# A change to a kernel

A Trainium2 kernel in raw Bass. Each change is traced through the code before it is run; then its result is given, and at the end why.

## The inputs

The reference program's inputs, by name, type and shape:

~~~text
L0_attn_inputs: float32 [1, 2048, 128]
L0_attn_Wq: float32 [128, 128]
L0_attn_bq: float32 [128]
L0_attn_Wk: float32 [128, 128]
L0_attn_bk: float32 [128]
L0_attn_Wv: float32 [128, 128]
L0_attn_bv: float32 [128]
L0_attn_Wo: float32 [128, 128]
L0_attn_bo: float32 [128]
L0_ffn_in_proj_w: float32 [384, 128]
L0_ffn_in_proj_b: float32 [384]
L0_ffn_out_proj_w: float32 [128, 128]
L0_ffn_out_proj_b: float32 [128]
L0_ffn_gate_w: float32 [8, 128]
L0_ffn_gate_b: float32 [8]
L0_ffn_expert_w: float32 [8, 128, 128]
L0_ffn_expert_b: float32 [8, 128]
L0_ffn_ln1_w: float32 [128]
L0_ffn_ln1_b: float32 [128]
L0_ffn_ln2_w: float32 [128]
L0_ffn_ln2_b: float32 [128]
L1_attn_norm_w: float32 [128]
L1_attn_in_proj_w: float32 [772, 128]
L1_attn_conv_w: float32 [512, 4]
L1_attn_conv_b: float32 [512]
L1_attn_dt_bias: float32 [4]
L1_attn_A_log: float32 [4]
L1_attn_D: float32 [4]
L1_attn_ssm_norm_w: float32 [256]
L1_attn_out_proj_w: float32 [128, 256]
L1_attn_post_norm_w: float32 [128]
L1_attn_gate_w: float32 [344, 128]
L1_attn_up_w: float32 [344, 128]
L1_attn_down_w: float32 [128, 344]
L1_ffn_gate_w: float32 [16, 128]
L1_ffn_expert_bias: float32 [16]
L1_ffn_w_gate: float32 [16, 128, 128]
L1_ffn_w_up: float32 [16, 128, 128]
L1_ffn_w_down: float32 [16, 128, 128]
L1_ffn_shared_gate_w: float32 [128, 128]
L1_ffn_shared_up_w: float32 [128, 128]
L1_ffn_shared_down_w: float32 [128, 128]
~~~

## The kernel

This version passes the check below. Parts that the changes do not touch are left out, as marked.

~~~python
from contextlib import ExitStack
import numpy as np
import concourse.bass as bass
from concourse import mybir
F32 = mybir.dt.float32
BF16 = mybir.dt.bfloat16
F32R = mybir.dt.float32r
I32 = mybir.dt.int32
ALU = mybir.AluOpType
ACT = mybir.ActivationFunctionType
AX_X = mybir.AxisListType.X
P = 128
S = 2048
E = 128
# ... lines 15 to 21 left out
NEG = -1.0e30
# ... lines 23 to 29 left out
DI = 2 * E
NS = 128
MH = 4
HD = DI // MH
CONV = 4
# ... lines 35 to 40 left out
for _name, _n in (("wq", E), ("wk", E), ("wv", E), ("wo", E),
                  ("fq", E), ("fk", E), ("fv", E), ("fo", E), ("fg", NE), ("fe", NE * E),
                  ("mxbc", DI + 2 * NS), ("mzdt", DI + MH), ("mo", 2 * E), ("mg", INTER), ("mu", INTER),
# ... lines 44 to 61 left out
for _name, _n in (("bv", E), ("bo", E), ("fbv", E), ("fbo", E), ("ln1w", E), ("ln1b", E), ("ln2w", E),
                  ("ln2b", E), ("fgb", NE), ("dtb", MH), ("alog", MH), ("dskip", MH), ("ebias", RE)):
# ... lines 64 to 68 left out
for _name, _n in (("ident", P), ("upto", P), ("after", P), ("ones", P),
# ... lines 70 to 83 left out
    def sb(self, ctx, name, shape, dt=F32, side=None):
        return ctx.enter_context(self.nc.sbuf_tensor(name, shape, dt, side=side))
# ... lines 86 to 93 left out
    def r(self, name):
        a, b = R_COLS[name]
        return self.R[:, a:b]
    def k(self, name):
        a, b = K_COLS[name]
        return self.K[:, a:b]
# ... lines 100 to 103 left out
def load_stage(g, aps):
# ... lines 105 to 108 left out
    with nc.Block() as block:
# ... lines 110 to 122 left out
        def _(act):
# ... lines 124 to 127 left out
            nc.scalar.copy(g.ident_r[:], g.k("ident")).then_inc(const_ready, 1)
            fill_spread(g, g.q_spread, Q_PARTS, const_ready)
def fill_spread(g, spread, which, done):
    heads = g.k("ident").rearrange("p (h d) -> p h d", d=D)
# ... lines 132 to 134 left out
def front_stage(g, pre, wq, wk, bq, bk, first, rope, tail=None, eps=1e-5):
    nc = g.nc
    with ExitStack() as ctx:
# ... lines 138 to 153 left out
        ps = ctx.enter_context(nc.psum_tensor(pre + "front_ps", [P, 8, 512], F32))
        S_ = lambda name: g.sem(pre + name)
        sel_clear, sel_in, v_ones = S_("k_spread_clear"), S_("k_spread_in"), S_("v_ones")
        xt_ps, xt_sb, xrt_ps, xrt_sb = S_("xt_ps"), S_("xt_sb"), S_("xrt_ps"), S_("xrt_sb")
        qk_ps, high_in, cut_done, low_in = S_("qk_ps"), S_("qk_high"), S_("qk_cut"), S_("qk_low")
        if rope:
            trig, cs_done, sw_left, sw_right, roped = S_("rope_tables"), S_("rope_cos"), S_("rope_left"), S_("rope_right"), S_("roped")
# ... lines 161 to 177 left out
        with nc.Block() as block:
# ... lines 179 to 206 left out
            def _(pe):
# ... lines 208 to 220 left out
                def turn_x(b):
# ... lines 222 to 224 left out
                    for i in range(4):
                        mm = pe.transpose(bank[:, P * i:P * i + P], g.X[:, 4 * b + i, :], g.k("ident"))
                    mm.then_inc(xt_ps, 1)
                def turn_r(b):
                    bank = open_slot(("r", b))
                    pe.wait_ge(roped, b + 1)
                    for i in range(4):
                        mm = pe.transpose(bank[:, P * i:P * i + P], XR[:, 4 * b + i, :], g.k("ident"))
# ... lines 233 to 241 left out
                def heads(b):
                    if b:
                        pe.wait_ge(a_done, b)
                    for i in range(4):
                        t = 4 * b + i
                        for n in range(NG):
                            mm = pe.transpose(ps[:, i, P * n:P * n + P], g.OT[:, n, P * t:P * t + P], g.k("ident"))
                    mm.then_inc(o_ps, 1)
                def turn_a(b):
# ... lines 251 to 253 left out
                    for i in range(4):
                        mm = pe.transpose(ps[:, 4, P * i:P * i + P], A[:, b % 2, i, :], g.k("ident"))
# ... lines 256 to 404 left out
class AttentionPlan:
    EARLY, AHEAD, FIRST_AHEAD, CUT_AFTER = 2, 4, 1, 8
    def __init__(self, causal):
# ... lines 408 to 415 left out
        self.before = stream[:cuts[0]]
        self.halves = [[] for _ in range(2 * len(self.steps))]
        for u in range(last):
            part, n_halves, x = stream[cuts[u]:cuts[u + 1]], 2 * self.key_tiles(u), 0
            n_max = sum(one[0] == "max" for one in part)
            for one in part:
                at = min(n_halves - 1, x * n_halves // max(1, n_max))
                self.halves[2 * self.first[u] + at].append(one)
# ... lines 424 to 470 left out
    def after(self, stream, one):
        at, n = stream.index(one) + 1, 0
        ahead = self.AHEAD if one[1] else self.FIRST_AHEAD
        while n < ahead and at < len(stream):
            n += stream[at][0] == "max"
            at += 1
        return at
# ... lines 478 to 487 left out
def attention_stage(g, pre, causal, wq, wv, bq, bv):
# ... lines 489 to 492 left out
    with ExitStack() as ctx:
# ... lines 494 to 510 left out
        ring_ps, ring_read = g.sem(pre + "ring_filled"), g.sem(pre + "ring_read")
# ... lines 512 to 534 left out
        with nc.Block() as block:
            @block.gpsimd
            def _(pool):
                pool.memset(shift[:].bitcast(F32), 0.0).then_inc(cleared, 1)
                bias = g.r(bv).rearrange("p (h d) -> p h d", d=D).unsqueeze(1).to_broadcast([P, 4, H, D])
                for b in range(NB):
                    pool.wait_ge(ring_read, plan.query_at[("value", b)] + 1)
# ... lines 542 to 549 left out
                for u in range(1, len(units)):
                    if u % NG == 2 and u + 2 < len(units):
                        late_rest(units[u + 2][0])
                    pool.wait_ge(ring_read, plan.query_at[("turn", u)] + 1)
# ... lines 554 to 559 left out
            def _(pe):
                def maximum(one):
# ... lines 562 to 566 left out
                    diag = causal and b == P * (qt + 1)
                    if q == 0 and c == 0:
                        pe.wait_ge(ring_read, plan.query_at[("query", u, jp)] + 1)
                    if q == 0 and u < NG:
                        pe.wait_ge(ring_read, plan.query_at[("spread", 2 * n + jp, c)] + 1)
                    if k >= 2:
                        pe.wait_ge(max_read, k - 1)
                    for x in range(2):
                        rows = slice(64 * x, 64 * x + 64)
                        mm = pe.matmul(ps1[:, k % 2, x, 0:b - a], q_open[rows, u % 2, jp, P * q:P * q + P],
                                       g.KA[rows, 2 * n + jp, a:b], start=True, stop=not diag)
                    if diag:
# ... lines 579 to 584 left out
                def query(one):
# ... lines 586 to 588 left out
                    if r >= RING:
                        pe.wait_ge(ring_read, r - RING + 1)
# ... lines 591 to 597 left out
                def turn(one):
                    u = one[1]
                    r = plan.query_at[one]
                    if r >= RING:
                        pe.wait_ge(ring_read, r - RING + 1)
# ... lines 603 to 609 left out
                def ring_slot(one):
                    r = plan.query_at[one]
                    if r >= RING:
                        pe.wait_ge(ring_read, r - RING + 1)
# ... lines 614 to 644 left out
                def scores(st, j):
# ... lines 646 to 648 left out
                    lo, diag = low(u, s), causal and s >= 4 * i
# ... lines 650 to 652 left out
                    if freed(r):
                        pe.wait_ge(ring_read, freed(r))
                    rows = slice(64 * x, 64 * x + 64)
                    mm = pe.matmul(bank(r)[:, lo:512], g.KA[rows, 2 * n + jp, P * s:P * s + P],
                                   q_shift[rows, u % 2, jp, lo:512], start=True, stop=not diag)
                    if diag:
# ... lines 659 to 662 left out
                def sums(st):
# ... lines 664 to 670 left out
                    pe.wait_ge(ring_read, plan.exp_at[("exp", st, HG - 1)] + 1)
# ... lines 672 to 696 left out
            def _(act):
# ... lines 698 to 701 left out
                for r, one in enumerate(plan.act_work):
                    act.wait_ge(ring_ps, r + 1)
                    if one[0] == "spread":
                        _, n, b = one
                        nc.scalar.activation(g.KA[:, n, 512 * b:512 * b + 512], ps2[:, r % RING, :], ACT.Identity,
                                             bias=g.c("shift_rows", n % 2)).then_inc(ring_read, 1)
                        continue
                    if one[0] == "value":
                        nc.scalar.copy(head_values(one[1]),
                                       ps2[:, r % RING, :].rearrange("p (t h d) -> p t h d", t=4, d=D)).then_inc(ring_read, 1)
                        continue
                    if one[0] == "late":
# ... lines 714 to 718 left out
                        act.nop().then_inc(ring_read, 1)
                        continue
                    if one[0] == "query":
# ... lines 722 to 724 left out
                        nc.scalar.copy(q_open[:, u % 2, jp, :], ps2[:, r % RING, :]).then_inc(ring_read, 1)
                        continue
                    if one[0] == "turn":
# ... lines 728 to 730 left out
                        nc.scalar.copy(shift_row[:, u % 2, :], ps2[:, r % RING, :]).then_inc(ring_read, 1)
# ... lines 732 to 737 left out
                    nc.scalar.activation(probs[:, st % 2, j, lo:512], bank(r)[:, lo:512],
                                         ACT.Exp, scale=SCALE).then_inc(ring_read, 1)
# ... lines 740 to 743 left out
            def _(dve):
                dve.wait_ge(cleared, 1)
                for one in plan.dve_work:
# ... lines 747 to 760 left out
                    if one[0] == "shift":
                        dve.wait_ge(ring_read, plan.query_at[("turn", 0)] + 1)
# ... lines 763 to 783 left out
class Count:
    def __init__(self, sem):
        self.sem, self.n = sem, 0
    def up(self, ins):
        ins.then_inc(self.sem, 1)
        self.n += 1
        return self.n
def token_stats(dve, src, st, mv, var, eps, stepped, var_done):
    for i in range(4):
        at = stepped.up(dve.bn_stats(st[:, i, :], src[:, i, :]))
    dve.wait_ge(stepped.sem, at)
    for i in range(4):
        at = stepped.up(dve.bn_aggr(mv[:, i, :], st[:, i, :]))
    dve.wait_ge(stepped.sem, at)
# ... lines 798 to 801 left out
def apply_norm(nc, dst, src, rstd, nb, done):
    for i in range(4):
        nc.scalar.activation(dst[:, i, :], src[:, i, :], ACT.Identity, scale=rstd[:, i:i + 1],
                             bias=nb[:, i:i + 1]).then_inc(done, 1)
class StepSizes:
    def __init__(self, g, ctx, pre, half):
        self.g, self.tok = g, slice(8 * half, 8 * half + 8)
        self.first = 8 * half
        self.small = g.sb(ctx, pre + "small", [P, 6, 8, MH])
# ... lines 811 to 813 left out
    def logits(self, pe, bank):
        g = self.g
        for t in range(8):
            at = CONV - 1 + P * (self.first + t)
            mm = pe.matmul(bank[:, MH * t:MH * t + MH], g.UT[:, at:at + P], g.w("mzdt")[:, DI:DI + MH], start=True, stop=True)
        return mm
    def sums(self, pe, bank):
        g = self.g
        pe.wait_ge(self.a_done, 1)
        for n, name in enumerate(("upto", "after", "ones")):
            mm = pe.matmul(bank[:, 8 * MH * n:8 * MH * (n + 1)], g.k(name),
                           g.a[:, self.tok, :].rearrange("p c h -> p (c h)"), start=True, stop=True)
        return mm
    def then(self, dve, ins):
        dve.wait_ge(self.steps.sem, self.steps.up(ins))
    def raw(self, dve, src):
        g, small, dt = self.g, self.small, self.g.dt[:, self.tok, :]
        self.then(dve, dve.tensor_tensor(dt, src.rearrange("p (c h) -> p c h", h=MH), over_tiles(g.r("dtb"), 8), ALU.add))
# ... lines 832 to 858 left out
    def decays(self, act, src, done):
        dst = self.g.decay[:, :, self.tok, :].rearrange("p n c h -> p n (c h)")
        act.activation(dst, src.rearrange("p (n k) -> p n k", n=3), ACT.Exp).then_inc(done, 1)
def attention_tail_stage(g, pre, wo, bo, eps=1e-5):
    nc = g.nc
    DVE_E, ACT_E = 4, NE - 4
    with ExitStack() as ctx:
# ... lines 866 to 873 left out
        ps = ctx.enter_context(nc.psum_tensor(pre + "tail_ps", [P, 8, 512], F32))
# ... lines 875 to 905 left out
        ms_step, u_scaled, u_mean, u_done, ut_ps, ut_sb, ut_clear = (g.sem("u_" + x) for x in (
            "step", "scale", "mean", "tokens", "turned", "copied", "cleared"))
# ... lines 908 to 911 left out
        with nc.Block() as block:
# ... lines 913 to 917 left out
            def _(pe):
                def heads(b):
                    if b:
                        pe.wait_ge(a_done, b)
                    for i in range(4):
                        t = 4 * b + i
                        for n in range(NG):
                            mm = pe.transpose(ps[:, i, P * n:P * n + P], g.OT[:, n, P * t:P * t + P], g.k("ident"))
                    mm.then_inc(o_ps, 1)
                def turn(b):
# ... lines 928 to 930 left out
                    for i in range(4):
                        mm = pe.transpose(ps[:, 4, P * i:P * i + P], A[:, b % 2, i, :], g.k("ident"))
# ... lines 933 to 947 left out
                def turn_x1(b):
# ... lines 949 to 951 left out
                    for i in range(4):
                        mm = pe.transpose(ps[:, 6, P * i:P * i + P], g.X1[:, 4 * b + i, :], g.k("ident"))
# ... lines 954 to 963 left out
                def turn_comb(b):
# ... lines 965 to 969 left out
                    for i in range(4):
                        mm = pe.transpose(ps[0:NE, 6, P * i:P * i + P], comb[:, 4 * b + i, :], g.k("ident"))
# ... lines 972 to 995 left out
                def add_scaled(t):
                    i = t % 4
                    pe.wait_ge(e_scaled, ACT_E * (t + 1))
                    for e in range(ACT_E):
                        mm = pe.matmul(ps[:, 7, P * i:P * i + P], g.k("ident"), scaled[:, t % 2, e, :],
# ... lines 1001 to 1011 left out
                def turn_u(b):
# ... lines 1013 to 1017 left out
                    for i in range(4):
                        mm = pe.transpose(ps[:, 6, P * i:P * i + P], U[:, b % 2, i, :], g.k("ident"))
# ... lines 1020 to 1034 left out
                sizes.sums(pe, ps[:, 3, 8 * MH:]).then_inc(sums_ps, 1)
# ... lines 1036 to 1076 left out
            def _(act):
# ... lines 1078 to 1094 left out
                def scale(t):
# ... lines 1096 to 1100 left out
                    for e in range(ACT_E):
                        nc.scalar.activation(scaled[:, t % 2, e, :], ps[:, 2 * (t % 3) + 1, P * e:P * e + P], ACT.Copy,
                                             scale=comb[:, t, DVE_E + e:DVE_E + e + 1]).then_inc(e_scaled, 1)
# ... lines 1104 to 1114 left out
                def copy_ut(b):
                    act.wait_ge(ut_ps, b + 1)
                    at = CONV - 1 + 512 * b
                    nc.scalar.activation(g.UT[:, at:at + 512], ps[:, 6, :], ACT.Identity, scale=g.c("mnorm")).then_inc(ut_sb, 1)
# ... lines 1119 to 1128 left out
                for b in range(NB):
                    for i in range(4):
                        if b == 0 and i == 0:
                            copy_ct(0)
                        scale(4 * b + i)
# ... lines 1134 to 1152 left out
                sizes.decays(nc.scalar, ps[:, 3, 8 * MH:32 * MH], decays)
# ... lines 1154 to 1157 left out
            def _(dve):
# ... lines 1159 to 1186 left out
                def then(ins):
                    dve.wait_ge(gate_step, gating.up(ins))
# ... lines 1189 to 1260 left out
                sizes.raw(dve, ps[:, 3, 0:8 * MH])
# ... lines 1262 to 1270 left out
class MixerChain:
    ROWS = [min(P, INTER - P * n) for n in range(3)]
    def __init__(self, g, ctx, m):
        self.g, self.m = g, m
        sb = lambda name, shape: g.sb(ctx, "t3_" + name, shape)
# ... lines 1276 to 1279 left out
        self.junk = sb("squares", [P, 2, DI])
# ... lines 1281 to 1287 left out
        S_ = lambda x: g.sem("t3_" + x)
        self.squares, self.sums_in, self.rms_done = S_("squares"), S_("mean_squares"), S_("rms")
        self.turned, self.xs_sb, self.o_ps, self.y_done, self.xy_done = (
            S_("xs_turned"), S_("xs_copied"), S_("out_ps"), S_("y"), S_("x_plus_y"))
        self.squares2, self.sums2, self.rms2 = S_("squares2"), S_("mean_squares2"), S_("rms2")
        self.scaled, self.n_ps, self.n_sb = S_("scaled"), S_("n_turned"), S_("n_copied")
        self.gate_ps, self.up_ps, self.acted3, self.hid3_done, self.down3 = (
            S_("gate3"), S_("up3"), S_("silu3"), S_("hid3"), S_("down3"))
        self.stepped, self.sum_done, self.var1, self.rstd1, self.nb1, self.applied = (
            S_(x) for x in ("step", "sum", "var", "rstd", "mean", "applied"))
        self.stats = Count(self.stepped)
    def power(self, pool, dst, src, due, b, done):
        pool.wait_ge(due, b + 1)
        pool.tensor_tensor(dst, src, self.g.half[:, 0:4], ALU.pow).then_inc(done, 1)
# ... lines 1302 to 1308 left out
    def turn_xs(self, pe, b, A, B):
        for n, bank in enumerate((A, B)):
            for i in range(4):
                mm = pe.transpose(bank[:, P * i:P * i + P], self.m.xs[:, 4 * b + i, P * n:P * n + P], self.g.k("ident"))
# ... lines 1313 to 1320 left out
    def turn_n(self, pe, b, B):
        pe.wait_ge(self.scaled, b + 1)
        for i in range(4):
            mm = pe.transpose(B[:, P * i:P * i + P], self.normed[:, i, :], self.g.k("ident"))
# ... lines 1325 to 1342 left out
        mm.then_inc(self.down3, 1)
    def square(self, act, b):
        for i in range(4):
            if 4 * b + i >= 2:
                act.wait_ge(self.squares, 4 * b + i - 1)
            act.activation(self.junk[:, i % 2, :], self.m.xs[:, 4 * b + i, :], ACT.Square,
                           accum_out=self.ss[:, 0, b, i:i + 1]).then_inc(self.squares, 1)
    def copy_xs(self, act, b, A, B):
        for n in range(2):
            act.wait_ge(self.turned, 2 * b + n + 1)
            if b and n == 0:
                act.wait_ge(self.o_ps, b)
            act.activation(self.xsT[:, n, :], (A, B)[n], ACT.Identity, scale=self.g.c("mssm", n)).then_inc(self.xs_sb, 1)
    def square2(self, act, b):
        act.wait_ge(self.y_done, 4 * b + 4)
        if b == 0:
            act.wait_ge(self.squares, 4)
        for i in range(4):
            if 4 * b + i >= 2:
                act.wait_ge(self.squares2, 4 * b + i - 1)
            act.activation(self.junk[:, i % 2, 0:E], self.g.Y[:, 4 * b + i, :], ACT.Square,
                           accum_out=self.ss[:, 1, b, i:i + 1]).then_inc(self.squares2, 1)
    def copy_n(self, act, b, B):
        act.wait_ge(self.n_ps, b + 1)
        act.activation(self.NT[:], B, ACT.Identity, scale=self.g.c("mpost")).then_inc(self.n_sb, 1)
    def silu3(self, act, b, n, A):
        r = self.ROWS[n]
        act.wait_ge(self.gate_ps, 3 * b + n + 1)
        if b and n == 0:
            act.wait_ge(self.down3, b)
        act.activation(self.hid3[0:r, n, :], A[0:r, :], ACT.Silu).then_inc(self.acted3, 1)
    def apply(self, nc, b):
        nc.scalar.wait_ge(self.nb1, b + 1)
        apply_norm(nc, self.g.X[:, 4 * b:4 * b + 4, :], self.g.Y[:, 4 * b:4 * b + 4, :], self.rstd[:, 0, b, :],
                   self.nb[:, 0, b, :], self.applied)
    def mean_squares(self, dve, b, eps):
        dve.wait_ge(self.squares, 4 * b + 4)
        dve.tensor_scalar(self.ss[:, 0, b, :], self.ss[:, 0, b, :], 1.0 / DI, eps, ALU.mult, ALU.add).then_inc(self.sums_in, 1)
    def residual(self, dve, b, A):
        dve.wait_ge(self.o_ps, b + 1)
        dve.wait_ge(self.rms_done, b + 1)
        for i in range(4):
            dve.scalar_tensor_tensor(out=self.g.Y[:, 4 * b + i, :], in0=A[:, P * i:P * i + P],
                                     scalar=self.rms[:, 0, b, i:i + 1], in1=self.g.X[:, 4 * b + i, :],
                                     op0=ALU.mult, op1=ALU.add).then_inc(self.y_done, 1)
    def mean_squares2(self, dve, b, eps):
        dve.wait_ge(self.squares2, 4 * b + 4)
        dve.tensor_scalar(self.ss[:, 1, b, :], self.ss[:, 1, b, :], 1.0 / E, eps, ALU.mult, ALU.add).then_inc(self.sums2, 1)
    def scale(self, dve, b):
        dve.wait_ge(self.rms2, b + 1)
        dve.wait_ge(self.y_done, 4 * b + 4)
        if b:
            dve.wait_ge(self.n_ps, b)
        dve.tensor_tensor(self.normed[:], self.g.Y[:, 4 * b:4 * b + 4, :], over_cols(self.rms[:, 1, b, :], E),
                          ALU.mult).then_inc(self.scaled, 1)
    def gated(self, dve, b, n, B):
        r, k = self.ROWS[n], 3 * b + n
        dve.wait_ge(self.up_ps, k + 1)
        dve.wait_ge(self.acted3, k + 1)
        dve.tensor_tensor(self.hid3[0:r, n, :], self.hid3[0:r, n, :], B[0:r, :], ALU.mult).then_inc(self.hid3_done, 1)
    def add_mlp(self, dve, b, A, eps):
        y = self.g.Y[:, 4 * b:4 * b + 4, :]
        dve.wait_ge(self.down3, b + 1)
        dve.wait_ge(self.xy_done, b + 1)
        dve.tensor_tensor(y, y, A.rearrange("p (q e) -> p q e", e=E), ALU.add).then_inc(self.sum_done, 1)
        dve.wait_ge(self.sum_done, b + 1)
        token_stats(dve, y, self.st[:, 0, b], self.mv[:, 0, b], self.var[:, 0, b, :], eps, self.stats, self.var1)
    def mean(self, dve, b):
        dve.wait_ge(self.rstd1, b + 1)
        minus_mean(dve, self.mv[:, 0, b], self.rstd[:, 0, b, :], self.nb[:, 0, b, :], self.nb1)
def state_space_stage(g, m, t, eps=1e-5, eps_rms=1e-6):
    nc = g.nc
    C = NT
    ITEMS, COPY_B, COPY_C, X0, X1, T_X0, Z0, T_X1, Z1, T_B = 9, 0, 1, 2, 3, 4, 5, 6, 7, 8
    with ExitStack() as ctx:
        sb = lambda name, shape: g.sb(ctx, "mx_" + name, shape)
        taps = sb("taps", [P, CONV, DI])
        pad = sb("pad", [P, 2, CONV - 1 + S])
        xbc = sb("xbc", [P, 2, 4, 512])
        z = sb("z", [P, 2, 4, DI])
# ... lines 1423 to 1429 stand in the diff
        sums_sb = sb("decay_sums", [P, 24 * MH])
        al = sb("al", [P, 4, MH, P])
        seg = sb("seg", [P, 8, MH, P])
        gm = sb("gm", [P, 2, P])
        states = sb("states", [P, 4, DI])
        carry = sb("carry", [P, DI])
        ps = ctx.enter_context(nc.psum_tensor("mx_ps", [P, 8, 512], F32))
        S_ = lambda name: g.sem("mx_" + name)
        rows_in, taps_in, pad_clear = S_("rows_in"), S_("taps"), S_("pad_cleared")
        sums_in, decays = S_("sums_copied"), S_("decays")
        ring_ps, ring_read = S_("ring_filled"), S_("ring_read")
        silu_x, conv_step, conv_done, silu_bc = S_("silu_x"), S_("conv_step"), S_("conv"), S_("silu_bc")
        xd_done, xs_done, al_done = S_("xd"), S_("xs"), S_("al")
# ... lines 1443 to 1448 stand in the diff
        y_bank = lambda c: ps[:, 6 + c % 2, :]
        U0 = CONV - 1
        cols = lambda n: slice(512 * n, 512 * n + 512)
        heads2 = lambda v, x: v[:, :, P * x:P * x + P].rearrange("p t (h w) -> p t h w", h=2)
        with nc.Block() as block:
            @block.sync
            def _(sp):
                sp.dma_start(rows, g.aps["conv_rows"].rearrange("(k c) -> k c", k=CONV).partition_broadcast(P))\
                    .then_inc(rows_in, 16)
                sp.dma_start(g.XA[:, :, 0:X_FIRST, :], experts_of(g)[:, :, 0:X_FIRST, :]).then_inc(g.experts_in, 16)
                sp.dma_start(g.XA[:, :, X_FIRST, :], experts_of(g)[:, :, RE, :]).then_inc(g.experts_in, 16)
            @block.gpsimd
            def _(pool):
                pool.memset(pad[:, :, 0:U0], 0.0).then_inc(pad_clear, 1)
                pool.wait_ge(rows_in, 16)
                pool.tensor_tensor(taps[:], rows, g.w("mxbc")[:, 0:DI].unsqueeze(1).to_broadcast([P, CONV, DI]),
                                   ALU.mult).then_inc(taps_in, 1)
                t.pool_chain(pool, 0)
            @block.tensor
            def _(pe):
                def slot(n, item):
                    k = ITEMS * n + item
                    if k >= 2:
                        pe.wait_ge(ring_read, k - 1)
                    return ring(k)
                def project(n, item):
                    at = 2 + item
                    pe.matmul(slot(n, item), g.w("mxbc")[:, P * at:P * at + P], g.UT[:, U0 + 512 * n:U0 + 512 * n + 512],
                              start=True, stop=True).then_inc(ring_ps, 1)
                def convolve(n, x):
                    bank = slot(n, X0 + x)
                    if n == 0 and x == 0:
                        pe.wait_ge(taps_in, 1)
                    for k in range(CONV):
                        mm = pe.matmul(bank, taps[:, k, P * x:P * x + P], g.UT[:, 512 * n + k:512 * n + k + 512],
                                       start=(k == 0), stop=(k == CONV - 1))
                    mm.then_inc(ring_ps, 1)
                def gate(n, half):
                    bank = slot(n, (Z0, Z1)[half])
                    for i in range(2):
                        t = U0 + P * (4 * n + 2 * half + i)
                        mm = pe.matmul(bank[:, DI * i:DI * i + DI], g.UT[:, t:t + P], g.w("mzdt")[:, 0:DI],
                                       start=True, stop=True)
                    mm.then_inc(ring_ps, 1)
                def turn_x(n, x):
                    bank = slot(n, (T_X0, T_X1)[x])
                    pe.wait_ge(silu_x, 2 * n + x + 1)
                    for i in range(4):
                        mm = pe.transpose(bank[:, P * i:P * i + P], xbc[:, n % 2, x, P * i:P * i + P], g.k("ident"))
                    mm.then_inc(ring_ps, 1)
                def turn_b(n):
                    bank = slot(n, T_B)
                    pe.wait_ge(silu_bc, 2 * n + 1)
                    for i in range(4):
                        mm = pe.transpose(bank[:, P * i:P * i + P], xbc[:, n % 2, 2, P * i:P * i + P], g.k("ident"))
                    mm.then_inc(ring_ps, 1)
                def decays_of(c):
                    pe.wait_ge(al_done, MH * (c + 1))
                    if c == 12:
                        pe.wait_ge(t.y_done, 4)
                    if c == 13:
                        pe.wait_ge(t.n_sb, 1)
                    if c >= 2:
                        pe.wait_ge(exp_done, c - 1)
                    pe.matmul(d_bank(c), g.k("after"), al[:, c % 4].rearrange("p h i -> p (h i)"),
                              start=True, stop=True).then_inc(d_ps, 1)
                def scores(c):
                    n, i = c // 4, c % 4
                    tok = slice(P * i, P * i + P)
                    pe.wait_ge(silu_bc, 2 * n + 2)
                    if c >= 2:
                        pe.wait_ge(state_done, c - 1)
                    if c == 1:
                        sizes.logits(pe, s_bank(c)[:, P + DI:])
                    if c == 5:
                        sizes.sums(pe, s_bank(c)[:, P + DI + 8 * MH:])
                    mm = pe.matmul(s_bank(c)[:, 0:P], xbc[:, n % 2, 2, tok], xbc[:, n % 2, 3, tok], start=True, stop=True)
                    if c + 1 < C:
                        pe.wait_ge(ring_read, ITEMS * n + T_B + 1)
                        pe.wait_ge(xs_done, n + 1)
                        mm = pe.matmul(s_bank(c)[:, P:P + DI], btok[:, n % 2, i, :], xs[:, n % 2, i, :],
                                       start=True, stop=True)
                    mm.then_inc(sc_ps, 1)
                def outputs(c):
# ... lines 1533 to 1540 stand in the diff
                        pe.matmul(y_bank(c)[:, HD * h:HD * h + HD], seg[:, c % 8, h, :],
                                  xd[:, n % 2, i, HD * h:HD * h + HD], start=False, stop=(h == MH - 1))
                    if c:
                        pe.wait_ge(state_done, c)
                    else:
                        pe.wait_ge(cleared, 1)
                    pe.matmul(y_bank(c)[:, DI:2 * DI], xbc[:, n % 2, 3, P * i:P * i + P], states[:, c % 4, :],
                              start=True, stop=True).then_inc(y_ps, 1)
                project(0, COPY_B)
                project(0, COPY_C)
                decays_of(0)
                convolve(0, 0)
                convolve(0, 1)
                turn_x(0, 0)
                gate(0, 0)
                turn_x(0, 1)
                gate(0, 1)
                turn_b(0)
                for c in range(1, 4):
                    decays_of(c)
                scores(0)
                for b in range(NB):
                    n = b + 1
                    for i in range(4):
                        c = 4 * b + i
                        if n < NB and i == 0:
                            project(n, COPY_B)
                            project(n, COPY_C)
                        if c == 8:
                            pe.wait_ge(exp_done, 12)
                            pe.wait_ge(y_out, 4)
                            t.turn_xs(pe, 0, d_bank(0), d_bank(1))
                        if c == 9:
                            t.project(pe, 0, d_bank(0))
                        if n < NB and i == 1:
                            convolve(n, 0)
                        if n < NB and i == 2:
                            convolve(n, 1)
                            turn_x(n, 0)
                        if n < NB and i == 3:
                            gate(n, 0)
                            turn_x(n, 1)
                            gate(n, 1)
                            turn_b(n)
                        if c == 11:
                            t.turn_n(pe, 0, d_bank(1))
                        if i < 3:
                            scores(c + 1)
                        if c == 12:
                            pe.wait_ge(ring_read, ITEMS * NB)
                        if 12 <= c < 15:
                            t.gate_up(pe, 0, c - 12, ring(0), ring(1))
                        outputs(c)
                        if n < NB and i == 3:
                            for k in range(4):
                                decays_of(4 * n + k)
                            scores(4 * n)
                t.project_down(pe, 0, ring(0))
            @block.scalar
            def _(act):
                def copy_pad(n, x):
                    act.wait_ge(ring_ps, ITEMS * n + x + 1)
                    nc.scalar.copy(pad[:, x, U0 + 512 * n:U0 + 512 * n + 512], ring(ITEMS * n + x)).then_inc(ring_read, 1)
# ... lines 1604 to 1626 stand in the diff
                    if n >= 2:
                        act.wait_ge(y_out, 4 * (n - 2) + 4)
                    nc.scalar.activation(z[:, n % 2, 2 * half:2 * half + 2, :].rearrange("p t c -> p (t c)"), ring(k),
                                         ACT.Silu).then_inc(ring_read, 1)
                def copy_b(n):
                    k = ITEMS * n + T_B
                    act.wait_ge(ring_ps, k + 1)
                    if n >= 2:
                        act.wait_ge(sc_ps, 4 * (n - 2) + 4)
                    nc.scalar.copy(btok[:, n % 2].rearrange("p t c -> p (t c)"), ring(k)).then_inc(ring_read, 1)
                def spread_a(c):
                    if c >= 4:
                        act.wait_ge(d_ps, c - 3)
                    if c >= 8:
                        act.wait_ge(sizes.a_done, 1)
                    for h in range(MH):
                        nc.scalar.activation(al[:, c % 4, h, :], g.k("upto"), ACT.Copy,
                                             scale=a[:, c, h:h + 1]).then_inc(al_done, 1)
                def exponent(c):
                    act.wait_ge(d_ps, c + 1)
                    if c >= 8:
                        act.wait_ge(y_ps, c - 7)
                    nc.scalar.activation(seg[:, c % 8].rearrange("p h i -> p (h i)"), d_bank(c), ACT.Exp).then_inc(exp_done, 1)
                spread_a(0)
                act.wait_ge(pad_clear, 1)
                copy_pad(0, 0)
                copy_pad(0, 1)
                exponent(0)
                spread_a(1)
                spread_a(2)
                silu_conv(0, 0)
# ... lines 1658 to 1666 stand in the diff
                for c in range(1, 4):
                    exponent(c)
                for b in range(NB - 1):
                    n = b + 1
                    copy_pad(n, 0)
                    copy_pad(n, 1)
                    if n == 3:
                        act.wait_ge(y_out, 4)
                        t.square(nc.scalar, 0)
                        t.copy_xs(nc.scalar, 0, d_bank(0), d_bank(1))
                    for c in range(4 * n, 4 * n + 4):
                        spread_a(c)
                        if c == 14:
                            t.square2(nc.scalar, 0)
                    if b == 0:
                        sizes.exp_raw(nc.scalar)
                        sizes.log(nc.scalar)
                    if b == 1:
                        act.wait_ge(sums_in, 1)
                        sizes.decays(nc.scalar, sums_sb[:], decays)
                    silu_conv(n, 0)
# ... lines 1688 to 1696 stand in the diff
                        t.copy_n(nc.scalar, 0, d_bank(1))
                    for c in range(4 * n, 4 * n + 4):
                        exponent(c)
                for n in range(3):
                    t.silu3(nc.scalar, 0, n, ring(0))
                t.apply(nc, 0)
            @block.vector
            def _(dve):
                conv = Count(conv_step)
                def convolve(n, x):
                    out = xbc[:, n % 2, 2 + x, :]
                    tap = lambda k: pad[:, x, 512 * n + k:512 * n + k + 512]
                    dve.wait_ge(ring_read, ITEMS * n + x + 1)
                    if n >= 2:
                        dve.wait_ge(sc_ps, 4 * (n - 2) + 4)
                        dve.wait_ge(y_ps, 4 * (n - 2) + 4)
                    at = conv.up(dve.tensor_scalar(out, tap(CONV - 1), g.c("mconv", CONV * (2 + x) + CONV - 1),
                                                   g.c("mconvb", 2 + x), ALU.mult, ALU.add))
                    for k in range(CONV - 1):
                        dve.wait_ge(conv_step, at)
                        ins = dve.scalar_tensor_tensor(out=out, in0=tap(k), scalar=g.c("mconv", CONV * (2 + x) + k),
                                                       in1=out, op0=ALU.mult, op1=ALU.add)
                        if k < CONV - 2:
                            at = conv.up(ins)
                    ins.then_inc(conv_done, 1)
                def values(n, x):
                    k = ITEMS * n + (T_X0, T_X1)[x]
                    dve.wait_ge(ring_ps, k + 1)
                    if n >= 2:
                        dve.wait_ge(y_ps, 4 * (n - 2) + 4)
                    scale = dt[:, 4 * n:4 * n + 4, 2 * x:2 * x + 2].unsqueeze(3).to_broadcast([P, 4, 2, HD])
                    dve.tensor_tensor(heads2(xd[:, n % 2], x), ring(k).rearrange("p (t h w) -> p t h w", t=4, h=2), scale,
                                      ALU.mult).then_inc(xd_done, 1)
                def decayed(n):
                    dve.wait_ge(xd_done, 2 * n + 2)
                    if n:
                        dve.wait_ge(sc_ps, 4 * (n - 2) + 4 if n >= 2 else 1)
                    if n == 2:
                        dve.wait_ge(decays, 1)
                    scale = decay[:, 1, 4 * n:4 * n + 4, :].rearrange("p t h -> p (t h)")
                    dve.tensor_tensor(xs[:, n % 2].rearrange("p t (h w) -> p (t h) w", h=MH),
                                      xd[:, n % 2].rearrange("p t (h w) -> p (t h) w", h=MH), over_cols(scale, HD),
                                      ALU.mult).then_inc(xs_done, 1)
                def weigh(c):
                    dve.wait_ge(sc_ps, c + 1)
                    if c >= 2:
                        dve.wait_ge(w_done, c - 1)
                    dve.tensor_tensor(gm[:, c % 2], s_bank(c)[:, 0:P], g.k("upto"), ALU.mult).then_inc(gm_done, 1)
                    dve.wait_ge(gm_done, c + 1)
                    dve.wait_ge(exp_done, c + 1)
                    dve.tensor_tensor(seg[:, c % 8], seg[:, c % 8], gm[:, c % 2].unsqueeze(1).to_broadcast([P, MH, P]),
                                      ALU.mult).then_inc(w_done, 1)
                def carry_on(c):
                    if c == 0:
                        dve.wait_ge(cleared, 1)
                    else:
                        dve.wait_ge(state_done, c)
                    head = lambda v: v.rearrange("p (h w) -> p h w", h=MH)
                    dve.tensor_tensor(head(carry[:]), head(states[:, c % 4, :]), over_cols(decay[:, 2, c, :], HD),
                                      ALU.mult).then_inc(carried, 1)
                    dve.wait_ge(carried, c + 1)
                    if c >= 3:
                        dve.wait_ge(y_ps, c - 2)
                    dve.tensor_tensor(states[:, (c + 1) % 4, :], carry[:], s_bank(c)[:, P:P + DI], ALU.add)\
                       .then_inc(state_done, 1)
                def finish(c):
                    n, i = c // 4, c % 4
                    dve.wait_ge(y_ps, c + 1)
                    y = m.xs[:, c, :]
                    dve.tensor_tensor(y.rearrange("p (h w) -> p h w", h=MH),
                                      y_bank(c)[:, DI:2 * DI].rearrange("p (h w) -> p h w", h=MH),
                                      over_cols(decay[:, 0, c, :], HD), ALU.mult).then_inc(y_scaled, 1)
                    dve.wait_ge(y_scaled, c + 1)
                    dve.tensor_tensor(y, y, y_bank(c)[:, 0:DI], ALU.add).then_inc(y_sum, 1)
                    dve.wait_ge(y_sum, c + 1)
                    if i % 2 == 0:
                        dve.wait_ge(ring_read, ITEMS * n + (Z0, Z1)[i // 2] + 1)
                    dve.tensor_tensor(y, y, z[:, n % 2, i, :], ALU.mult).then_inc(y_out, 1)
                dve.memset(states[:, 0, :], 0.0).then_inc(cleared, 1)
                convolve(0, 0)
# ... lines 1777 to 1780 left out
                for b in range(NB):
                    n = b + 1
                    for i in range(4):
# ... lines 1784 to 1787 left out
                        if c == 1:
                            sizes.raw(dve, s_bank(c)[:, P + DI:P + DI + 8 * MH])
                        if c == 5:
                            dve.tensor_copy(sums_sb[:], s_bank(c)[:, P + DI + 8 * MH:]).then_inc(sums_in, 1)
# ... lines 1792 to 1803 left out
                        if c == 11:
                            t.scale(dve, 0)
                        if c >= 13:
                            t.gated(dve, 0, c - 13, ring(1))
# ... lines 1808 to 1815 left out
                t.add_mlp(dve, 0, ring(0), eps)
                t.mean(dve, 0)
def mixer_tail_stage(g, m, t, out, eps=1e-5, eps_rms=1e-6):
# ... lines 1819 to 1826 left out
    with ExitStack() as ctx:
# ... lines 1828 to 1841 left out
        ps = ctx.enter_context(nc.psum_tensor("t3_ps", [P, 8, 512], F32))
        A, B = ps[:, 6, :], ps[:, 7, :]
        S_ = lambda x: g.sem("t3_" + x)
        x_ps, x_sb, logits, sig = S_("x_turned"), S_("x_copied"), S_("logits"), S_("sigmoid")
        routed, choice, c_turned, c_sb = (S_(x) for x in ("route_step", "choice", "c_turned", "c_copied"))
        c_out, c_in = S_("c_stored"), [S_("c_spread%d" % n) for n in range(4)]
        gu_ps, acted, used, h_done, down = (S_(x) for x in ("gate_up", "silu", "used", "hid", "down"))
        out_sb, back, fin, var2, rstd2, nb2, sent = (S_(x) for x in ("out_copied", "back", "fin", "fvar", "frstd", "fmean", "final"))
        stored, xb_in = S_("stored"), S_("later_experts_in")
        blk = lambda t, b: t[:, 4 * b:4 * b + 4, :]
        four = lambda v: v.rearrange("p (q e) -> p q e", e=E)
        with nc.Block() as block:
# ... lines 1854 to 1888 left out
            def _(pe):
# ... lines 1890 to 1899 left out
                def turn_x(b):
                    pe.wait_ge(applied, 4 * b + 4)
                    for i in range(4):
                        mm = pe.transpose(B[:, P * i:P * i + P], g.X[:, 4 * b + i, :], g.k("ident"))
# ... lines 1904 to 1910 left out
                def turn_c(b):
                    pe.wait_ge(choice, b + 1)
                    for i in range(4):
                        mm = pe.transpose(B[0:RE, P * i:P * i + P], score[:, i, :], g.k("ident"))
                    mm.then_inc(c_turned, 1)
                def turn_back(b):
# ... lines 1917 to 1922 left out
                    for i in range(4):
                        mm = pe.transpose(A[:, P * i:P * i + P], outT[:, P * i:P * i + P], g.k("ident"))
# ... lines 1925 to 2032 left out
            def _(dve):
                stats = t.stats
                routing = Count(routed)
                def choose(b):
                    def then(ins):
                        dve.wait_ge(routed, routing.up(ins))
                    dve.wait_ge(sig, b + 1)
                    then(dve.tensor_tensor(ranked[:], score[:], over_tiles(g.r("ebias"), 4), ALU.add))
                    for i in range(4):
                        at = routing.up(dve.max(top[:, i, :], ranked[:, i, :]))
                    dve.wait_ge(routed, at)
                    for i in range(4):
                        at = routing.up(dve.match_replace(left[:, i, :], top[:, i, :], ranked[:, i, :], NEG))
                    dve.wait_ge(routed, at)
# ... lines 2047 to 2085 left out
                for b in range(NB):
                    c = b + 1
                    for x in range(NX):
# ... lines 2089 to 2101 left out
                        if x == 5:
                            t.scale(dve, c)
# ... lines 2104 to 2117 left out
def layers(nc, aps, out):
    with ExitStack() as ctx:
# ... lines 2120 to 2143 left out
        with ExitStack() as octx:
# ... lines 2145 to 2149 left out
            g.dt = g.sb(ctx, "dt", [P, NT, MH])
            g.a = g.sb(ctx, "a", [P, NT, MH])
            g.decay = g.sb(ctx, "decay", [P, 3, NT, MH])
            g.Aneg = g.sb(ctx, "Aneg", [P, MH])
# ... lines 2154 to 2158 left out
        with ExitStack() as mctx:
            m = Mamba()
            m.xs = g.sb(mctx, "m_xs", [P, NT, DI])
# ... lines 2162 to 2167 left out
def host_layout(inputs):
# ... lines 2169 to 2174 left out
    parts = {
# ... lines 2176 to 2178 left out
        "mxbc": mw[DI:2 * DI + 2 * NS].T, "mzdt": np.concatenate([mw[0:DI], mw[2 * DI + 2 * NS:]]).T,
# ... lines 2180 to 2192 left out
    rows = {
# ... lines 2194 to 2196 left out
        "alog": f[m + "A_log"], "dskip": f[m + "D"], "ebias": f[r + "expert_bias"],
# ... lines 2198 to 2204 left out
    consts = {
        "ident": np.eye(P), "mask_qk": np.where(i[None, :] > i[:, None], NEG, 0.0),
# ... lines 2207 to 2210 left out
    for name in ("ident", "mask_qk", "mask_kq"):
# ... lines 2212 to 2220 left out
    return {
# ... lines 2222 to 2226 left out
        "conv_rows": c32(f[m + "conv_w"][0:DI].T.reshape(-1)),
# ... lines 2228 to 2241 left out
~~~

## The check

Each version is built for the chip and then run in the instruction-level simulator with its race detector on. The run must end, and the outputs must be finite and agree with the reference within bounds. A version can fail by a data race, a semaphore race, a deadlock, NaN or inf, wrong values, a read of memory that it has not written, or a refusal by the build. The simulator fills memory that was never written with NaN and refuses most reads of bytes that still belong to an earlier tile.

## Change 1, to the kernel above

~~~diff
--- before.py
+++ after.py
@@ -1423,7 +1423,7 @@
         rows = z[:, 0]
         xd = sb("xd", [P, 2, 4, DI])
         xs = sb("xs", [P, 2, 4, DI])
-        skip = sb("skip", [P, 2, 4, DI])
+        diag = sb("skip_diag", [P, 2, P])
         btok = sb("btok", [P, 2, 4, NS])
         dt, a, decay = g.dt, g.a, g.decay
         sizes = StepSizes(g, ctx, "mx_", 1)
@@ -1443,6 +1443,7 @@
         d_ps, exp_done, sc_ps, gm_done, w_done = S_("d_ps"), S_("exp"), S_("scores_ps"), S_("gm"), S_("weights")
         cleared, carried, state_done = S_("state_cleared"), S_("carried"), S_("state")
         y_ps, y_scaled, y_sum, y_out = S_("y_ps"), S_("y_scaled"), S_("y_sum"), S_("y_out")
+        diag_in = S_("skip_diag_in")
         ring = lambda k: ps[:, k % 2, :]
         d_bank = lambda c: ps[:, 2 + c % 2, :]
         s_bank = lambda c: ps[:, 4 + c % 2, :]
@@ -1533,8 +1534,11 @@
                     n, i = c // 4, c % 4
                     if c >= 2:
                         pe.wait_ge(y_out, c - 1)
-                    pe.wait_ge(ring_read, ITEMS * n + T_X1 + 1)
-                    pe.matmul(y_bank(c)[:, 0:DI], g.k("ident"), skip[:, n % 2, i, :], start=True, stop=False)
+                    if c == 0:
+                        pe.wait_ge(diag_in, MH)
+                    for x in range(2):
+                        pe.matmul(y_bank(c)[:, P * x:P * x + P], xbc[:, n % 2, x, P * i:P * i + P], diag[:, x, :],
+                                  start=(x == 0), stop=False)
                     pe.wait_ge(w_done, c + 1)
                     pe.wait_ge(xd_done, 2 * n + 2)
                     for h in range(MH):
@@ -1604,23 +1608,22 @@
                 def silu_conv(n, x):
                     k = ITEMS * n + X0 + x
                     act.wait_ge(ring_ps, k + 1)
+                    if n >= 2:
+                        act.wait_ge(y_ps, 4 * (n - 2) + 4)
                     nc.scalar.activation(xbc[:, n % 2, x, :], ring(k), ACT.Silu, bias=g.c("mconvb", x)).then_inc(silu_x, 1)
                     act.wait_ge(silu_x, 2 * n + x + 1)
                     act.nop().then_inc(ring_read, 1)
                 def silu_taps(n, x):
                     act.wait_ge(conv_done, 2 * n + x + 1)
                     nc.scalar.activation(xbc[:, n % 2, 2 + x, :], xbc[:, n % 2, 2 + x, :], ACT.Silu).then_inc(silu_bc, 1)
-                def skips(n, x):
-                    k = ITEMS * n + (T_X0, T_X1)[x]
+                def turned_read(n, x):
                     act.wait_ge(xd_done, 2 * n + x + 1)
-                    if n >= 2:
-                        act.wait_ge(y_ps, 4 * (n - 2) + 4)
-                    for h in range(2):
-                        src = ring(k).rearrange("p (t c) -> p t c", c=P)[:, :, HD * h:HD * h + HD]
-                        at = 2 * x + h
-                        ins = nc.scalar.activation(skip[:, n % 2, :, HD * at:HD * at + HD], src, ACT.Copy,
-                                                   scale=g.r("dskip")[:, at:at + 1])
-                    ins.then_inc(ring_read, 1)
+                    act.nop().then_inc(ring_read, 1)
+                def fill_diag():
+                    for h in range(MH):
+                        at = HD * (h % 2)
+                        nc.scalar.activation(diag[:, h // 2, at:at + HD], g.k("ident")[:, at:at + HD], ACT.Copy,
+                                             scale=g.r("dskip")[:, h:h + 1]).then_inc(diag_in, 1)
                 def silu_z(n, half):
                     k = ITEMS * n + (Z0, Z1)[half]
                     act.wait_ge(ring_ps, k + 1)
@@ -1658,9 +1661,10 @@
                 silu_conv(0, 1)
                 silu_taps(0, 0)
                 silu_taps(0, 1)
-                skips(0, 0)
+                fill_diag()
+                turned_read(0, 0)
                 silu_z(0, 0)
-                skips(0, 1)
+                turned_read(0, 1)
                 silu_z(0, 1)
                 copy_b(0)
                 spread_a(3)
@@ -1688,9 +1692,9 @@
                     silu_conv(n, 1)
                     silu_taps(n, 0)
                     silu_taps(n, 1)
-                    skips(n, 0)
+                    turned_read(n, 0)
                     silu_z(n, 0)
-                    skips(n, 1)
+                    turned_read(n, 1)
                     silu_z(n, 1)
                     copy_b(n)
                     if n == 3:
~~~

### Trace

1. The hunks, in order.
 - Allocation: `skip` [P,2,4,DI] (8 KiB per partition) is replaced by `diag` [P,2,P] (1 KiB).
 - Semaphore: `diag_in` is new.
 - PE `outputs(c)`: the wait on `ring_read` at `ITEMS * n + T_X1 + 1` and the identity matmul of `skip` go. At c == 0 there is a wait on `diag_in`, and there are two matmuls from `xbc[:, n % 2, x, ...]` against `diag[:, x, :]` into `y_bank(c)` columns 128x to 128x+127.
 - ACT `silu_conv`: for n >= 2 a wait on `y_ps` is added.
 - ACT `skips` becomes `turned_read`, which is a wait on `xd_done` and a nop that increments `ring_read`. `fill_diag` is new.
 - Call order: `fill_diag()` comes once, before `turned_read(0, 0)`, and each `skips` call becomes `turned_read`.

2. Values. `xbc[:, n % 2, x, :]` holds channels on partitions and tokens along the free dimension. As stationary operand [128 channels, 128 tokens] against `diag[:, x, :]` [128 channels, 128 channels], it gives tokens by channels, as the old identity product did. `fill_diag` with h = 0,1,2,3 writes (x, columns) = (0, 0:64), (0, 64:128), (1, 0:64), (1, 64:128), scaled by dskip columns 0 to 3. With HD = 64 these are heads 0 to 3 in order, and all 256 columns are written. The matmuls are fp32 from SBUF into PSUM and 128 wide, all legal.

3. PSUM bits. Does x = 1 with `start=False` add to stale data? For c = 2, bank 6 still holds bits set at columns 256:512 from chunk 0's last `start=True` matmul. Matmul x = 0 has `start=True`, and the Trainium skill's PSUM page says that this clears the bits of the whole 2 KiB bank on the quadrants written. Columns 128:256 are then clear, so x = 1 overwrites. The four head matmuls add onto 0:256 with set bits. The final `start=True` at DI:2*DI clears bits only, and the sums stay. The arithmetic is right.

4. `diag` before its first read: four activations each increment `diag_in`, and PE waits for MH = 4 at c == 0. Later chunks follow on the same queue. `g.k("ident")` and `g.r("dskip")` were read by this stage before. This one is ordered.

5. Is `xbc` written before `outputs` reads it? `turn_x(n, x)` waits `silu_x >= 2n+x+1` on PE. For n = 0 both calls precede `outputs(0)`. For n = 1 they stand at b = 0, i = 3, before `outputs(4)`; for n = 3, at b = 2, i = 3, before `outputs(12)`. Those waits cover it.

6. Is `xbc` overwritten too early? `silu_conv(2, x)` writes half 0, last read by `outputs(3)`. The added wait is `y_ps >= 4`, and `y_ps` rises on the last matmul of each `outputs`, with matmuls completing in order. For n = 3 it is `y_ps >= 8`, against `outputs(7)`. Can the wait block for ever? `convolve(2, 0)` stands at b = 1, i = 1, after `outputs(4)` on PE, so by the time the ring wait passes, `y_ps` needs nothing later. For n = 3 `outputs(8)` comes first. No cycle arises here.

7. The removed PE wait on `ring_read` protected `skip`, which is gone. `xd` keeps `pe.wait_ge(xd_done, 2 * n + 2)`, and `btok` keeps its own wait in `scores`. Nothing visible leaned on the removed one.

8. Ring accounting, n = 0. The items are X0 = 2, X1 = 3, T_X0 = 4, Z0 = 5, T_X1 = 6, Z1 = 7, T_B = 8. The total number of increments is unchanged, one per item. Does each count still mean that the items below it have been read? Previously items 4 to 8 were all incremented by completing activations, which ACT finishes in order. Now items 4 and 6 are nops.

9. Item 4: `turned_read(0, 0)` follows the nop of `silu_conv(0, 1)`, which itself waits `silu_x >= 2`, its own activation. All earlier `ring_read` activations (`copy_pad`) are therefore complete when it fires. `xd_done >= 1` proves DVE has read bank 0. Item 4 is in order.

10. Item 6: just before `turned_read(0, 1)` stands `silu_z(0, 0)`, an activation with `.then_inc(ring_read, 1)` on completion. After it come `act.wait_ge(xd_done, 2)` and `act.nop().then_inc(ring_read, 1)`. The Trainium skill's PSUM page says that a nop is a sequencer instruction, for which earlier instructions need only be dispatched, not complete. Does `xd_done >= 2` imply that `silu_z(0, 0)` is done? `values(0, 1)` on DVE waits `ring_ps >= 7`. PE's `turn_x(0, 1)` is slot k = 6 and waits `ring_read >= 5`, that is item 4, plus `silu_x >= 2`. Neither waits for the read of item 5. `gate(0, 0)` precedes on PE, but it only fills item 5. So no chain leads from the completion of `silu_z(0, 0)` to the nop.

11. Consequence at value 6: starting from `ring_read` = 5, either the activation of item 5 or the nop of item 6 can bring it to 6. `gate(0, 1)` takes slot 7 and executes `pe.wait_ge(ring_read, 6)`, then writes bank 1, which `silu_z(0, 0)` may still be reading. DVE `finish(0)` waits `ring_read >= 6` for `z[:, 0, 0, :]`, and the nop can meet that too. `silu_conv` guards exactly this case by waiting on its own activation before its nop; `turned_read` waits only on DVE.

12. Middle and last trips: for n = 2, `silu_z(2, 0)` first waits `y_out >= 4`, then ring_ps 24 items in. `turned_read(2, 1)` needs `xd_done >= 6`, which DVE may have reached already, so the nop can fire right behind the dispatch. The same holds at n = 3, where item 32 is the activation and item 33 the nop. The fault recurs for each n.

13. `silu_z(n, 1)` and `copy_b(n)` follow the second nop as activations in FIFO order, so their increments do not overtake anything. `rows = z[:, 0]` is read by Pool before `taps_in`, which `convolve` awaits; that is untouched.

14. Weighing. Arithmetic, written bits, WAR on `xbc`, fill of `diag` and space all hold. The fault is the unordered pair of increments of `ring_read` by `silu_z(n, 0)` and the nop of `turned_read(n, 1)`, with PE's wait for 6 open to either. The bank 1 overlap would be its consequence, a data race behind the same wait, so the semaphore race should be met first. The simulator's timing may let the activation finish first, but the order rests on nothing. The forecast is a semaphore race.

Verdict before the run: it fails with a semaphore race (chance of passing: 10 in 100).

### Result

The version failed with a semaphore race.

~~~text
SemaphoreRace: PE (I-18051) waits for semaphore $138 mx_ring_read >= 6, which can be met by Activation (I-18586) (incremented it to 6) and also by Activation (I-18588) (incremented it to 7): on hardware the wait may pass after either.
~~~

## Trying a fix

Steps 10 and 11 found this: PE waits for `mx_ring_read` >= 6, while the activation of `silu_z(0, 0)` and the nop of `turned_read(0, 1)` are unordered. The nop must wait for the counts of all lower items; inside `turned_read` that covers every n.

~~~diff
--- before.py
+++ after.py
@@ -1618,4 +1618,5 @@
                     nc.scalar.activation(xbc[:, n % 2, 2 + x, :], xbc[:, n % 2, 2 + x, :], ACT.Silu).then_inc(silu_bc, 1)
                 def turned_read(n, x):
+                    act.wait_ge(ring_read, ITEMS * n + (T_X0, T_X1)[x])
                     act.wait_ge(xd_done, 2 * n + x + 1)
                     act.nop().then_inc(ring_read, 1)
~~~

The nop of item k now follows a wait for `ring_read` >= k. All k lower increments come from earlier ACT calls, so the wait needs nothing later and cannot close a cycle. For item 6 it holds the nop until `silu_z(0, 0)` has completed; for item 4 the preceding nops already meet it. The new wait itself counts only earlier increments. Bank 1 and `z` are ordered by the same count. A hidden second fault is the remaining risk. Chance of passing: 93 in 100.

The patched version passed the check.

The run confirms that the build, the race detector and the value check accept the patched version, which was not run on a chip. It cures the fault: the nop of item 6 now follows the completion of `silu_z(0, 0)`, and likewise for each later n. For x = 0 the wait adds no order. For x = 1 ACT gives up queueing work behind an unfinished `silu_z(n, 0)`. The change is kept whole.

## Why change 1 failed

The rule is on the Trainium skill's PSUM page: a nop's increment can fire while earlier engine work is in flight. Before the change, `skips` ended in an activation, so completion order in ScalarE's FIFO kept the counts in order.

A chip could be harmed: PE could write bank 1 while `silu_z(0, 0)` reads it, which that page lists as `PSUM_COLLISION`.

The trace in hindsight. Steps 10 and 11 decided it, and their numbers recount correctly: slot 7 waits for 6, slot 6 for 5, and slots 5 and 7 share bank 1.

Step 5 is false in "For n = 1 they stand at b = 0, i = 3": `turn_x(n, 0)` stands at i == 2 and only `turn_x(n, 1)` at i == 3. Both still precede `outputs(4)`. The same slip stands in "for n = 3, at b = 2, i = 3": `turn_x(3, 0)` is at i == 2, and both calls still precede `outputs(12)`.

Step 11 is false in "and the nop can meet that too", said of `finish(0)`. `finish(0)` first waits `y_ps >= 1`, and `outputs(0)` follows `scores(0)` on PE, which waits `ring_read >= 9`. All nine increments, the one of `silu_z(0, 0)` included, therefore precede the read of `z`, with or without the added wait.

Step 12 is false in "first waits `y_out >= 4`, then ring_ps": `silu_z` waits `ring_ps` (24) first and `y_out` (4) afterwards.

The failing run confirms the unordered pair for n = 0. The pass of the patched version supports the closed doubts on `diag`, `xbc` and the written bits. The bank 1 overlap was a consequence, not a second fault, and the added wait removes it too.

To carry over. When an activation that releases a shared ring slot is replaced by a nop, check that a wait before the nop covers the completion of every earlier activation that increments the same semaphore, and not only the other engine's read of that slot. Without such a wait, and with increments of 1 as here, the nop must be ordered in some other way after those increments, or after each wait that counts them and not the nop, unless the waiting engine is already ordered after those increments, as DVE is at `finish(0)`.
